# Pacing of the second hot table's staging loads and of the first-layer weight load against the transposes of the first tile

A Trainium2 kernel in raw Bass, reviewed for correctness before it was run.

## The reference

~~~python
import numpy as np
import jax
import jax.numpy as jnp
def _softmax(x, axis=-1):
    return jax.nn.softmax(x, axis=axis)
def _gelu(x):
    return jax.nn.gelu(x, approximate=True)
def _silu(x):
    return jax.nn.silu(x)
def _sigmoid(x):
    return jax.nn.sigmoid(x)
def _layernorm(x, axis=-1, eps=1e-05):
    m = jnp.mean(x, axis=axis, keepdims=True)
    v = jnp.var(x, axis=axis, keepdims=True)
    return (x - m) / jnp.sqrt(v + eps)
def _scatter_add(tgt, idx, src, axis=0):
    return tgt.at[idx].add(src)
def _segment_sum(src, seg, n):
    return jax.ops.segment_sum(src, seg, n)
kernel_name = 'mk_dlrm_tower_d1_rec_r8_4d5736'
def setup_inputs(seed: int=0):
    np.random.seed(seed)
    _w = jnp.asarray
    def _rec_inputs():
        import jax
        import jax.numpy as jnp
        _tk = jax.random.key(seed)
        dense_ctx = jax.random.normal(jax.random.fold_in(_tk, 190), (512, 16), jnp.float32)
        ids = jnp.stack([jax.random.randint(jax.random.fold_in(_tk, 200 + f), (512,), 0, v, jnp.int32) for f, v in enumerate([1250, 1000, 1000, 1250, 1250, 1000, 1000, 12500, 1000, 1000, 1250, 12500, 1000, 1000, 1250, 1000, 1250, 1250, 12500, 1000, 1000, 1250, 1250, 1000, 1000, 1000, 12500, 1000, 12500, 1250, 12500, 1250])], axis=1)
        tbl_0 = 0.05 * jax.random.normal(jax.random.fold_in(_tk, 500 + 0), (1250, 256), jnp.float32)
        tbl_1 = 0.05 * jax.random.normal(jax.random.fold_in(_tk, 500 + 1), (1000, 256), jnp.float32)
        tbl_2 = 0.05 * jax.random.normal(jax.random.fold_in(_tk, 500 + 2), (1000, 256), jnp.float32)
        tbl_3 = 0.05 * jax.random.normal(jax.random.fold_in(_tk, 500 + 3), (1250, 256), jnp.float32)
        tbl_4 = 0.05 * jax.random.normal(jax.random.fold_in(_tk, 500 + 4), (1250, 256), jnp.float32)
        tbl_5 = 0.05 * jax.random.normal(jax.random.fold_in(_tk, 500 + 5), (1000, 256), jnp.float32)
        tbl_6 = 0.05 * jax.random.normal(jax.random.fold_in(_tk, 500 + 6), (1000, 256), jnp.float32)
        tbl_7 = 0.05 * jax.random.normal(jax.random.fold_in(_tk, 500 + 7), (12500, 256), jnp.float32)
        tbl_8 = 0.05 * jax.random.normal(jax.random.fold_in(_tk, 500 + 8), (1000, 256), jnp.float32)
        tbl_9 = 0.05 * jax.random.normal(jax.random.fold_in(_tk, 500 + 9), (1000, 256), jnp.float32)
        tbl_10 = 0.05 * jax.random.normal(jax.random.fold_in(_tk, 500 + 10), (1250, 256), jnp.float32)
        tbl_11 = 0.05 * jax.random.normal(jax.random.fold_in(_tk, 500 + 11), (12500, 256), jnp.float32)
        tbl_12 = 0.05 * jax.random.normal(jax.random.fold_in(_tk, 500 + 12), (1000, 256), jnp.float32)
        tbl_13 = 0.05 * jax.random.normal(jax.random.fold_in(_tk, 500 + 13), (1000, 256), jnp.float32)
        tbl_14 = 0.05 * jax.random.normal(jax.random.fold_in(_tk, 500 + 14), (1250, 256), jnp.float32)
        tbl_15 = 0.05 * jax.random.normal(jax.random.fold_in(_tk, 500 + 15), (1000, 256), jnp.float32)
        tbl_16 = 0.05 * jax.random.normal(jax.random.fold_in(_tk, 500 + 16), (1250, 256), jnp.float32)
        tbl_17 = 0.05 * jax.random.normal(jax.random.fold_in(_tk, 500 + 17), (1250, 256), jnp.float32)
        tbl_18 = 0.05 * jax.random.normal(jax.random.fold_in(_tk, 500 + 18), (12500, 256), jnp.float32)
        tbl_19 = 0.05 * jax.random.normal(jax.random.fold_in(_tk, 500 + 19), (1000, 256), jnp.float32)
        tbl_20 = 0.05 * jax.random.normal(jax.random.fold_in(_tk, 500 + 20), (1000, 256), jnp.float32)
        tbl_21 = 0.05 * jax.random.normal(jax.random.fold_in(_tk, 500 + 21), (1250, 256), jnp.float32)
        tbl_22 = 0.05 * jax.random.normal(jax.random.fold_in(_tk, 500 + 22), (1250, 256), jnp.float32)
        tbl_23 = 0.05 * jax.random.normal(jax.random.fold_in(_tk, 500 + 23), (1000, 256), jnp.float32)
        tbl_24 = 0.05 * jax.random.normal(jax.random.fold_in(_tk, 500 + 24), (1000, 256), jnp.float32)
        tbl_25 = 0.05 * jax.random.normal(jax.random.fold_in(_tk, 500 + 25), (1000, 256), jnp.float32)
        tbl_26 = 0.05 * jax.random.normal(jax.random.fold_in(_tk, 500 + 26), (12500, 256), jnp.float32)
        tbl_27 = 0.05 * jax.random.normal(jax.random.fold_in(_tk, 500 + 27), (1000, 256), jnp.float32)
        tbl_28 = 0.05 * jax.random.normal(jax.random.fold_in(_tk, 500 + 28), (12500, 256), jnp.float32)
        tbl_29 = 0.05 * jax.random.normal(jax.random.fold_in(_tk, 500 + 29), (1250, 256), jnp.float32)
        tbl_30 = 0.05 * jax.random.normal(jax.random.fold_in(_tk, 500 + 30), (12500, 256), jnp.float32)
        tbl_31 = 0.05 * jax.random.normal(jax.random.fold_in(_tk, 500 + 31), (1250, 256), jnp.float32)
        _rk = jax.random.fold_in(_tk, 7)
        W_top1 = 0.0441942 * jax.random.normal(jax.random.fold_in(_tk, 801), (512, 512), jnp.float32)
        W_top2 = 0.0441942 * jax.random.normal(jax.random.fold_in(_tk, 802), (512, 256), jnp.float32)
        W_top3 = 0.0625 * jax.random.normal(jax.random.fold_in(_tk, 803), (256, 1), jnp.float32)
        b_top1 = jnp.zeros((512,), jnp.float32)
        b_top2 = jnp.zeros((256,), jnp.float32)
        return (dense_ctx, ids, tbl_0, tbl_1, tbl_2, tbl_3, tbl_4, tbl_5, tbl_6, tbl_7, tbl_8, tbl_9, tbl_10, tbl_11, tbl_12, tbl_13, tbl_14, tbl_15, tbl_16, tbl_17, tbl_18, tbl_19, tbl_20, tbl_21, tbl_22, tbl_23, tbl_24, tbl_25, tbl_26, tbl_27, tbl_28, tbl_29, tbl_30, tbl_31, W_top1, b_top1, W_top2, b_top2, W_top3)
    dense_ctx, ids, tbl_0, tbl_1, tbl_2, tbl_3, tbl_4, tbl_5, tbl_6, tbl_7, tbl_8, tbl_9, tbl_10, tbl_11, tbl_12, tbl_13, tbl_14, tbl_15, tbl_16, tbl_17, tbl_18, tbl_19, tbl_20, tbl_21, tbl_22, tbl_23, tbl_24, tbl_25, tbl_26, tbl_27, tbl_28, tbl_29, tbl_30, tbl_31, W_top1, b_top1, W_top2, b_top2, W_top3 = _rec_inputs()
    def _L0_rec_setup():
        import jax, jax.numpy as jnp
        import numpy as np
        B, N, D = (1024, 32, 256)
        key = jax.random.key(seed)
        x = jax.random.normal(key, (B, N, D), dtype=jnp.float32)
        return {'x': x}
    _L0_rec_all = _L0_rec_setup()
    _L0_rec_in = {k: v for k, v in _L0_rec_all.items() if k in ()}
    del _L0_rec_all
    return {'dense_ctx': dense_ctx, 'ids': ids, 'tbl_0': tbl_0, 'tbl_1': tbl_1, 'tbl_2': tbl_2, 'tbl_3': tbl_3, 'tbl_4': tbl_4, 'tbl_5': tbl_5, 'tbl_6': tbl_6, 'tbl_7': tbl_7, 'tbl_8': tbl_8, 'tbl_9': tbl_9, 'tbl_10': tbl_10, 'tbl_11': tbl_11, 'tbl_12': tbl_12, 'tbl_13': tbl_13, 'tbl_14': tbl_14, 'tbl_15': tbl_15, 'tbl_16': tbl_16, 'tbl_17': tbl_17, 'tbl_18': tbl_18, 'tbl_19': tbl_19, 'tbl_20': tbl_20, 'tbl_21': tbl_21, 'tbl_22': tbl_22, 'tbl_23': tbl_23, 'tbl_24': tbl_24, 'tbl_25': tbl_25, 'tbl_26': tbl_26, 'tbl_27': tbl_27, 'tbl_28': tbl_28, 'tbl_29': tbl_29, 'tbl_30': tbl_30, 'tbl_31': tbl_31, 'W_top1': W_top1, 'b_top1': b_top1, 'W_top2': W_top2, 'b_top2': b_top2, 'W_top3': W_top3}
def reference(dense_ctx, ids, tbl_0, tbl_1, tbl_2, tbl_3, tbl_4, tbl_5, tbl_6, tbl_7, tbl_8, tbl_9, tbl_10, tbl_11, tbl_12, tbl_13, tbl_14, tbl_15, tbl_16, tbl_17, tbl_18, tbl_19, tbl_20, tbl_21, tbl_22, tbl_23, tbl_24, tbl_25, tbl_26, tbl_27, tbl_28, tbl_29, tbl_30, tbl_31, W_top1, b_top1, W_top2, b_top2, W_top3):
    import jax
    import jax.numpy as jnp
    def _L0_rec_ref(x):
        import jax, jax.numpy as jnp
        import numpy as np
        B, N, D = (1024, 32, 256)
        b, n, d = x.shape
        iu, ju = jnp.triu_indices(n, k=1)
        dots = jnp.einsum('bnd,bmd->bnm', x, x)
        return dots[:, iu, ju]
    e = jnp.stack([tbl_0[ids[:, 0]], tbl_1[ids[:, 1]], tbl_2[ids[:, 2]], tbl_3[ids[:, 3]], tbl_4[ids[:, 4]], tbl_5[ids[:, 5]], tbl_6[ids[:, 6]], tbl_7[ids[:, 7]], tbl_8[ids[:, 8]], tbl_9[ids[:, 9]], tbl_10[ids[:, 10]], tbl_11[ids[:, 11]], tbl_12[ids[:, 12]], tbl_13[ids[:, 13]], tbl_14[ids[:, 14]], tbl_15[ids[:, 15]], tbl_16[ids[:, 16]], tbl_17[ids[:, 17]], tbl_18[ids[:, 18]], tbl_19[ids[:, 19]], tbl_20[ids[:, 20]], tbl_21[ids[:, 21]], tbl_22[ids[:, 22]], tbl_23[ids[:, 23]], tbl_24[ids[:, 24]], tbl_25[ids[:, 25]], tbl_26[ids[:, 26]], tbl_27[ids[:, 27]], tbl_28[ids[:, 28]], tbl_29[ids[:, 29]], tbl_30[ids[:, 30]], tbl_31[ids[:, 31]]], axis=1)
    z = _L0_rec_ref(e)
    z = z.reshape(z.shape[0], -1)
    h = jnp.concatenate([z, dense_ctx], axis=1)
    h = jnp.maximum(h @ W_top1 + b_top1, 0.0)
    h = jnp.maximum(h @ W_top2 + b_top2, 0.0)
    y = h @ W_top3
    return y
_drawn_inputs = setup_inputs
def setup_inputs(seed=0):
    import zlib
    import numpy as np
    out = dict(_drawn_inputs(seed))
    spreads = {'b_top1': (0.0, 0.1), 'b_top2': (0.0, 0.1)}
    factors = {}
    for name, (base, spread) in spreads.items():
        noise = np.random.default_rng([zlib.crc32(name.encode()), seed]).standard_normal(out[name].shape)
        drawn = base * np.exp(spread * noise) if base else spread * noise
        out[name] = jnp.asarray(drawn.astype(out[name].dtype))
    for name, factor in factors.items():
        out[name] = (out[name] * factor).astype(out[name].dtype)
    return out
~~~

## The kernel before

This version passed the check below.

~~~python
from contextlib import ExitStack
import concourse.bass as bass
from concourse import mybir
P = 128
F = 32
D = 256
B = 512
DENSE = 16
H1, H2 = 512, 256
KD = D // P
FH = 2
HOT_ROWS = 1000
HP, HC = 125, 8
HH = HC // 2
UNIT = 32
FS = P // UNIT
SLOTS = F // FS
FX = FS - FH
PAIRS = SLOTS // 2
TILE = 128
TILES = B // TILE
UNITS = TILE // UNIT
HOT_B = B - TILE
EX = P // F
GROUPS = UNIT // EX
QJ = F // EX
N1, N2 = H1 // P, H2 // P
HI, LO = 0, 1
HOT_AFTER = {(0, 1): (0, 0), (0, 2): (0, 1), (2, 3): (1, 0), (3, 3): (1, 1)}
L1_AFTER = {(1, 0): 0, (1, 3): 1, (2, 0): 2, (2, 3): 3}
L2_AFTER, L3_AFTER = (3, 0), (3, 3)
def dlrm_program(nc, tables, row_ids, row_base, hot_ids, hot_row_number, dense_t, identity,
                 w1, b1, w2, b2, w3, y):
    f32, f32r, i32 = mybir.dt.float32, mybir.dt.float32r, mybir.dt.int32
    ACT = mybir.ActivationFunctionType
    ALU = mybir.AluOpType
    with ExitStack() as ctx:
        def sb(name, shape, dt=f32):
            return ctx.enter_context(nc.sbuf_tensor(name, shape, dt))
        def ps(name, shape):
            return ctx.enter_context(nc.psum_tensor(name, shape, f32))
        def sem(name):
            return ctx.enter_context(nc.semaphore(name))
        ids_sb = sb("ids_sb", [P, TILES * UNITS * SLOTS], i32)
        base_sb = sb("base_sb", [P, TILES * UNITS * SLOTS], i32)
        row_idx = sb("row_idx", [P, TILES * UNITS * SLOTS], i32)
        tile_idx = sb("tile_idx", [P, UNITS * SLOTS], i32)
        hot_ids_sb = sb("hot_ids_sb", [HP, FH, HOT_B], i32)
        hot_row_sb = sb("hot_row_sb", [HP, HC])
        one_hot = sb("one_hot", [HP, FH, HC, HOT_B], f32r)
        hot_table = sb("hot_table", [HP, FH, 2, HC, D], f32r)
        hot_t = sb("hot_t", [P, KD, HOT_B, FH])
        ident = sb("ident", [P, P])
        emb = sb("emb", [P, UNITS * SLOTS, D])
        emb_t = sb("emb_t", [P, 2, KD, UNIT, F])
        feat = sb("feat", [P, QJ, B])
        dense_sb = sb("dense_sb", [DENSE, B])
        w1_sb = sb("w1_sb", [P, QJ, H1])
        w2_sb = sb("w2_sb", [P, N1, H2])
        w3_sb = sb("w3_sb", [P, N2])
        b1_sb = sb("b1_sb", [P, N1])
        b2_sb = sb("b2_sb", [P, N2])
        h1 = sb("h1", [P, N1, TILE])
        h2 = sb("h2", [P, N2, TILE])
        y_sb = sb("y_sb", [1, B])
        def staged(f, half):
            words = HH * D
            place = w1_sb[0:HP, :, :].rearrange("p a b -> p (a b)")
            return place[:, (2 * f + half) * words:(2 * f + half + 1) * words]
        def hot_part(f, half, part):
            return hot_table[:, f, part, half * HH:(half + 1) * HH, :].rearrange("p k d -> p (k d)")
        tr_ps = [ps(f"tr_ps{i}", [P, KD, UNIT, 2 * FS]) for i in range(2)]
        dots_ps = [ps(f"dots_ps{i}", [P, GROUPS, P]) for i in range(2)]
        top_ps = [ps(f"top_ps{i}", [P, 4, P]) for i in range(2)]
        def hot_ps(c):
            return top_ps[c][:, 0:HOT_B // TILE, :].rearrange("p a b -> p (a b)")
        ids_loaded = sem("ids_loaded")
        hot_row_loaded = sem("hot_row_loaded")
        hot_ids_loaded = sem("hot_ids_loaded")
        table_loaded = [[sem(f"table_loaded{f}_{half}") for half in range(2)] for f in range(FH)]
        ident_loaded = sem("ident_loaded")
        dense_loaded = sem("dense_loaded")
        weights_loaded = sem("weights_loaded")
        idx_based = sem("idx_based")
        idx_ready = sem("idx_ready")
        gathered = [[sem(f"gathered{u}_{p}") for p in range(PAIRS)] for u in range(UNITS)]
        units_begun = sem("units_begun")
        one_hot_ready = sem("one_hot_ready")
        hi_split = sem("hi_split")
        lo_split = sem("lo_split")
        hot_done = sem("hot_done")
        hot_copied = sem("hot_copied")
        hot_in = sem("hot_in")
        transposed = sem("transposed")
        emb_t_ready = sem("emb_t_ready")
        dots_done = sem("dots_done")
        extracted_act = sem("extracted_act")
        extracted_dve = sem("extracted_dve")
        feat_cleared = sem("feat_cleared")
        l1_done = sem("l1_done")
        h1_ready = sem("h1_ready")
        l2_done = sem("l2_done")
        h2_ready = sem("h2_ready")
        l3_done = sem("l3_done")
        y_ready = sem("y_ready")
        y_stored = sem("y_stored")
        block = ctx.enter_context(nc.Block())
        @block.sync
        def _(sp):
            sp.dma_start(ids_sb[:], row_ids).then_inc(ids_loaded, 16)
            sp.dma_start(base_sb[:], row_base).then_inc(ids_loaded, 16)
            sp.dma_start(hot_row_sb[:], hot_row_number).then_inc(hot_row_loaded, 16)
            sp.dma_start(hot_ids_sb[:].rearrange("p f e -> p (f e)"),
                         hot_ids.partition_broadcast(HP)).then_inc(hot_ids_loaded, 16)
            for f in range(FH):
                if f > 0:
                    sp.wait_ge(transposed, PAIRS)
                first_row = tables.shape[0] - (FH - f) * HOT_ROWS
                table = tables[first_row:first_row + HOT_ROWS, :].rearrange("(p h k) d -> h p (k d)", h=2, k=HH)
                for half in range(2):
                    sp.dma_start(staged(f, half), table[half]).then_inc(table_loaded[f][half], 16)
                if f == 0:
                    sp.dma_start(ident[:], identity).then_inc(ident_loaded, 16)
                    sp.dma_start(dense_sb[:], dense_t).then_inc(dense_loaded, 16)
            sp.dma_start(w2_sb[:], w2).then_inc(weights_loaded, 16)
            sp.dma_start(w3_sb[:], w3).then_inc(weights_loaded, 16)
            sp.dma_start(b1_sb[:], b1).then_inc(weights_loaded, 16)
            sp.dma_start(b2_sb[:], b2).then_inc(weights_loaded, 16)
            sp.wait_ge(lo_split, 2 * FH)
            sp.dma_start(w1_sb[:], w1).then_inc(weights_loaded, 16)
            sp.wait_ge(y_ready, TILES)
            sp.dma_start(y, y_sb[:]).then_inc(y_stored, 16)
            sp.wait_ge(y_stored, 16)
        @block.gpsimd
        def _(pool):
            def gathers_of(u, t_first):
                return SLOTS if t_first or u % 2 == 0 else SLOTS - 1
            def gather_tile(t, t_first):
                for u in range(UNITS):
                    pool.wait_ge(idx_ready, t * UNITS + u + 1)
                    if not t_first:
                        pool.wait_ge(transposed, ((t - 1) * UNITS + u + 1) * PAIRS)
                    pool.sem_inc(units_begun, 1)
                    for s in range(gathers_of(u, t_first)):
                        slot = u * SLOTS + s
                        nc.gpsimd.indirect_dma_start(
                            emb[:, slot, :], None, tables,
                            bass.IndirectOffsetOnAxis(tile_idx[:, slot:slot + 1], 0),
                        ).then_inc(gathered[u][s // 2], 16)
            gather_tile(0, True)
            with pool.Fori(1, TILES) as t:
                gather_tile(t, False)
        @block.tensor
        def _(pe):
            def select_hot(f, c):
                pe.wait_ge(one_hot_ready, f + 1)
                if f > 0:
                    pe.wait_ge(hot_copied, (f - 1) * KD + c + 1)
                for half in range(2):
                    pe.wait_ge(lo_split, 2 * f + half + 1)
                    for part in (HI, LO):
                        for k in range(half * HH, (half + 1) * HH):
                            last = nc.tensor.matmul(hot_ps(c), hot_table[:, f, part, k, c * P:(c + 1) * P],
                                                    one_hot[:, f, k, :], start=(part == HI and k == 0),
                                                    stop=(part == LO and k == HC - 1))
                last.then_inc(hot_done, 1)
            def transpose_pair(t, u, p, t_first):
                slots = [2 * p, 2 * p + 1]
                if u % 2 == 1 and p == PAIRS - 1:
                    pe.wait_ge(gathered[u][p], 16 * t + 32)
                    slots = slots if t_first else slots[:1]
                else:
                    pe.wait_ge(gathered[u][p], 32 * t + 32)
                if not t_first or u > 0 or p >= 2:
                    pe.wait_ge(emb_t_ready, (t * UNITS + u) * PAIRS + p - 1)
                for s in slots:
                    for c in range(KD):
                        last = nc.tensor.transpose(tr_ps[p % 2][:, c, :, (s % 2) * FS:(s % 2 + 1) * FS],
                                                   emb[:, u * SLOTS + s, c * P:(c + 1) * P], ident[:])
                last.then_inc(transposed, 1)
            def products(n, u, half, hot, ps_used=True):
                if half == 0:
                    pe.wait_ge(emb_t_ready, (n + 1) * PAIRS)
                    if hot:
                        pe.wait_ge(hot_in, n - UNITS + 1)
                    if ps_used:
                        pe.wait_ge(extracted_act, n - 1)
                        pe.wait_ge(extracted_dve, n - 1)
                for g in range(half * GROUPS // 2, (half + 1) * GROUPS // 2):
                    for c in range(KD):
                        operand = emb_t[:, u % 2, c, g * EX:(g + 1) * EX, :].rearrange("p e f -> p (e f)")
                        last = nc.tensor.matmul(dots_ps[u % 2][:, g, :], operand, operand,
                                                start=(c == 0), stop=(c == KD - 1))
                if half == 1:
                    last.then_inc(dots_done, 1)
            def layer1(t, n, relu_before):
                if n == 0:
                    pe.wait_ge(extracted_act, (t + 1) * UNITS)
                    pe.wait_ge(extracted_dve, (t + 1) * UNITS)
                if relu_before:
                    pe.wait_ge(h1_ready, t * N1 + n - 1)
                for j in range(QJ):
                    last = nc.tensor.matmul(top_ps[n % 2][:, n // 2, 0:TILE], w1_sb[:, j, n * P:(n + 1) * P],
                                            feat[:, j, bass.ds(t * TILE, TILE)],
                                            start=(j == 0), stop=(j == QJ - 1))
                last.then_inc(l1_done, 1)
            def layer2(t):
                pe.wait_ge(h1_ready, (t + 1) * N1)
                for n in range(N2):
                    for k in range(N1):
                        last = nc.tensor.matmul(top_ps[n % 2][:, 2, 0:TILE], w2_sb[:, k, n * P:(n + 1) * P],
                                                h1[:, k, :], start=(k == 0), stop=(k == N1 - 1))
                    last.then_inc(l2_done, 1)
            def layer3(t):
                pe.wait_ge(h2_ready, (t + 1) * N2)
                for k in range(N2):
                    last = nc.tensor.matmul(top_ps[0][0:1, 3, 0:TILE], w3_sb[:, k:k + 1], h2[:, k, :],
                                            start=(k == 0), stop=(k == N2 - 1))
                last.then_inc(l3_done, 1)
            def unit(t, u, t_first, hot_before):
                for p in range(PAIRS):
                    transpose_pair(t, u, p, t_first)
                    if p in (1, 2) and not (t_first and u == 0):
                        products(t * UNITS + u - 1, (u - 1) % UNITS, p - 1, hot_before, not t_first or u > 2)
                    if t_first:
                        if (u, p) in HOT_AFTER:
                            select_hot(*HOT_AFTER[u, p])
                    else:
                        if (u, p) in L1_AFTER:
                            m = L1_AFTER[u, p]
                            layer1(t - 1, m, m >= 2)
                        if (u, p) == L2_AFTER:
                            layer2(t - 1)
                        if (u, p) == L3_AFTER:
                            layer3(t - 1)
            pe.wait_ge(ident_loaded, 16)
            for u in range(UNITS):
                unit(0, u, True, False)
            pe.wait_ge(weights_loaded, 5 * 16)
            for u in range(UNITS):
                unit(1, u, False, u > 0)
            with pe.Fori(2, TILES) as t:
                for u in range(UNITS):
                    unit(t, u, False, True)
            for half in range(2):
                products(TILES * UNITS - 1, UNITS - 1, half, True)
            for n in range(N1):
                layer1(TILES - 1, n, n >= 2)
            layer2(TILES - 1)
            layer3(TILES - 1)
        def blocks_out(t, u, e):
            for q in range(EX):
                first = 1 if q == 0 else 0
                src = dots_ps[u % 2][e * F:(e + 1) * F, :, e * F + q * QJ + first:e * F + (q + 1) * QJ]
                dst = feat[q * F:(q + 1) * F, first:QJ, bass.ds(t * TILE + u * UNIT, UNIT)]
                yield dst.rearrange("i j (g e) -> i g j e", e=EX)[:, :, :, e], src
        def pair_copies(u, p, t_first):
            def place(unit, s0, s1):
                return emb_t[:, unit, :, :, s0:s1].rearrange("p c e f -> p (c e) f")
            def rows(s0, s1):
                return tr_ps[p % 2][:, :, :, s0:s1].rearrange("p c e f -> p (c e) f")
            s0 = 2 * p * FS
            if p < PAIRS - 1 or t_first:
                return [(place(u % 2, s0, s0 + 2 * FS), rows(0, 2 * FS))]
            if u % 2 == 1:
                return [(place(1, s0, s0 + FS), rows(0, FS))]
            return [(place(0, s0, s0 + FS + FX), rows(0, FS + FX)),
                    (place(1, s0 + FS, s0 + FS + FX), rows(FS + FX, 2 * FS))]
        @block.scalar
        def _(act):
            def split_table(f, *halves):
                for half in halves or range(2):
                    act.wait_ge(table_loaded[f][half], 16)
                    nc.scalar.copy(hot_part(f, half, HI), staged(f, half)).then_inc(hi_split, 1)
            def copy_transposed(t, u, p, t_first):
                act.wait_ge(transposed, (t * UNITS + u) * PAIRS + p + 1)
                for dst, src in pair_copies(u, p, t_first):
                    last = nc.scalar.copy(dst, src)
                last.then_inc(emb_t_ready, 1)
            def extract(n, t, u):
                act.wait_ge(dots_done, n + 1)
                for e in range(EX // 2, EX):
                    for dst, src in blocks_out(t, u, e):
                        last = nc.scalar.copy(dst, src)
                last.then_inc(extracted_act, 1)
            def relu1(t, n):
                act.wait_ge(l1_done, t * N1 + n + 1)
                nc.scalar.activation(h1[:, n, :], top_ps[n % 2][:, n // 2, 0:TILE], ACT.Relu,
                                     bias=b1_sb[:, n:n + 1]).then_inc(h1_ready, 1)
            def relu2(t):
                for n in range(N2):
                    act.wait_ge(l2_done, t * N2 + n + 1)
                    nc.scalar.activation(h2[:, n, :], top_ps[n % 2][:, 2, 0:TILE], ACT.Relu,
                                         bias=b2_sb[:, n:n + 1]).then_inc(h2_ready, 1)
            def copy_y(t):
                act.wait_ge(l3_done, t + 1)
                nc.scalar.copy(y_sb[:, bass.ds(t * TILE, TILE)], top_ps[0][0:1, 3, 0:TILE]).then_inc(y_ready, 1)
            def unit(t, u, t_first):
                for p in range(PAIRS):
                    copy_transposed(t, u, p, t_first)
                    if p == 2 and not (t_first and u == 0):
                        extract(t * UNITS + u - 1, t if u > 0 else t - 1, (u - 1) % UNITS)
                    if t_first:
                        if (u, p) == (0, 0):
                            split_table(0)
                        if u == 1 and p >= 2:
                            split_table(1, p - 2)
                    else:
                        if (u, p) in L1_AFTER:
                            relu1(t - 1, L1_AFTER[u, p])
                        if (u, p) == L2_AFTER:
                            relu2(t - 1)
                        if (u, p) == L3_AFTER:
                            copy_y(t - 1)
            for u in range(UNITS):
                unit(0, u, True)
            act.wait_ge(weights_loaded, 5 * 16)
            with act.Fori(1, TILES) as t:
                for u in range(UNITS):
                    unit(t, u, False)
            extract(TILES * UNITS - 1, TILES - 1, UNITS - 1)
            for n in range(N1):
                relu1(TILES - 1, n)
            relu2(TILES - 1)
            copy_y(TILES - 1)
        @block.vector
        def _(dve):
            def refill_indices(t, u):
                nc.vector.tensor_copy(tile_idx[:, u * SLOTS:(u + 1) * SLOTS],
                                      row_idx[:, bass.ds((t * UNITS + u) * SLOTS, SLOTS)]).then_inc(idx_ready, 1)
            def build_one_hot(f):
                for k in range(HC):
                    last = nc.vector.tensor_scalar(one_hot[:, f, k, :], hot_ids_sb[:, f, :],
                                                   hot_row_sb[:, k:k + 1], None, ALU.is_equal)
                last.then_inc(one_hot_ready, 1)
            def split_table(f):
                for half in range(2):
                    dve.wait_ge(hi_split, 2 * f + half + 1)
                    nc.vector.tensor_tensor(hot_part(f, half, LO), staged(f, half),
                                            hot_part(f, half, HI).bitcast(f32), ALU.subtract).then_inc(lo_split, 1)
            def copy_hot(f, c):
                dve.wait_ge(hot_done, f * KD + c + 1)
                nc.vector.tensor_copy(hot_t[:, c, :, f], hot_ps(c)).then_inc(hot_copied, 1)
            def copy_hot_in(t, u):
                dve.wait_ge(transposed, (t * UNITS + u) * PAIRS + 1)
                nc.vector.tensor_copy(emb_t[:, u % 2, :, :, F - FH:F],
                                      hot_t[:, :, bass.ds((t - 1) * TILE + u * UNIT, UNIT), :]).then_inc(hot_in, 1)
            def extract(n, t, u):
                dve.wait_ge(dots_done, n + 1)
                for e in range(EX // 2):
                    for dst, src in blocks_out(t, u, e):
                        last = nc.vector.tensor_copy(dst, src)
                last.then_inc(extracted_dve, 1)
            def unit(t, u, t_first, more):
                if not t_first:
                    copy_hot_in(t, u)
                if not (t_first and u == 0):
                    extract(t * UNITS + u - 1, t if u > 0 else t - 1, (u - 1) % UNITS)
                if t_first:
                    for f, c in (HOT_AFTER[key] for key in sorted(HOT_AFTER) if key[0] == u):
                        copy_hot(f, c)
                if more:
                    dve.wait_ge(transposed, (t * UNITS + u + 1) * PAIRS)
                    refill_indices(t + 1, u)
            nc.vector.memset(feat[0:F, 0, :], 0.0).then_inc(feat_cleared, 1)
            dve.wait_ge(ids_loaded, 32)
            nc.vector.tensor_tensor(row_idx[:], ids_sb[:], base_sb[:], ALU.add).then_inc(idx_based, 1)
            dve.wait_ge(idx_based, 1)
            for u in range(UNITS):
                refill_indices(0, u)
            dve.wait_ge(hot_row_loaded, 16)
            dve.wait_ge(hot_ids_loaded, 16)
            for f in range(FH):
                build_one_hot(f)
                split_table(f)
                if f == 0:
                    dve.wait_ge(dense_loaded, 16)
                    dve.wait_ge(feat_cleared, 1)
                    nc.vector.tensor_copy(feat[0:DENSE, 0, :], dense_sb[:])
            for u in range(UNITS):
                unit(0, u, True, True)
            dve.wait_ge(hot_copied, FH * KD)
            with dve.Fori(1, TILES - 1) as t:
                for u in range(UNITS):
                    unit(t, u, False, True)
            for u in range(UNITS):
                unit(TILES - 1, u, False, False)
            extract(TILES * UNITS - 1, TILES - 1, UNITS - 1)
def kernel(**inputs):
    import numpy as np
    import concourse.bacc as bacc
    from concourse.bass_utils import run_bass_kernel_spmd
    tables = [np.asarray(inputs[f"tbl_{f}"]) for f in range(F)]
    hot = [f for f in range(F) if tables[f].shape[0] == HOT_ROWS][:FH]
    order = np.array([f for f in range(F) if f not in hot] + hot)
    ids = np.asarray(inputs["ids"])
    slots, examples = np.zeros((2, P, TILES, UNITS, SLOTS), np.int64)
    for t in range(TILES):
        for u in range(UNITS):
            unit = t * TILE + u * UNIT + np.arange(UNIT)
            for s in range(SLOTS):
                slots[:, t, u, s] = np.tile(s * FS + np.arange(FS), UNIT)
                examples[:, t, u, s] = np.repeat(unit, FS)
            if t > 0 and u % 2 == 0:
                slots[:, t, u, SLOTS - 1] = np.tile(F - FS + np.arange(FX), 2 * UNIT)
                examples[:, t, u, SLOTS - 1] = np.repeat(np.stack([unit, unit + UNIT], axis=1).reshape(-1), FX)
    slots, examples = slots.reshape(P, -1), examples.reshape(P, -1)
    starts = np.cumsum([0] + [tables[f].shape[0] for f in order[:-1]]).astype(np.int32)
    w_top1 = np.asarray(inputs["W_top1"])
    pairs = F * (F - 1) // 2
    lower, upper = np.sort(np.argsort(order)[np.stack(np.triu_indices(F, k=1))], axis=0)
    w1 = np.zeros((EX, F, QJ, H1), w_top1.dtype)
    w1[upper // QJ, lower, upper % QJ] = w_top1[:pairs]
    w1[0, :DENSE, 0] = w_top1[pairs:]
    def chunks(w, n):
        return np.ascontiguousarray(np.asarray(w).reshape(n, P, -1).transpose(1, 0, 2))
    arrays = {
        "tables": np.concatenate([tables[f] for f in order], axis=0),
        "row_ids": ids[examples, order[slots]],
        "row_base": starts[slots],
        "hot_ids": ids[TILE:, hot].T.reshape(-1),
        "hot_row_number": np.arange(HOT_ROWS, dtype=np.float32).reshape(HP, HC),
        "dense_t": np.ascontiguousarray(np.asarray(inputs["dense_ctx"]).T),
        "identity": np.eye(P, dtype=np.float32),
        "w1": w1.reshape(P, QJ, H1),
        "b1": chunks(inputs["b_top1"], N1)[:, :, 0],
        "w2": chunks(inputs["W_top2"], N1),
        "b2": chunks(inputs["b_top2"], N2)[:, :, 0],
        "w3": chunks(inputs["W_top3"], N2)[:, :, 0],
    }
    arrays = {name: np.ascontiguousarray(a) for name, a in arrays.items()}
    nc = bacc.Bacc("TRN2", target_bir_lowering=False, num_devices=1)
    aps = {name: nc.dram_tensor(name, a.shape, mybir.dt.from_np(a.dtype), kind="ExternalInput").ap()
           for name, a in arrays.items()}
    y = nc.dram_tensor("y", (1, B), mybir.dt.float32, kind="ExternalOutput").ap()
    dlrm_program(nc, y=y, **aps)
    result = run_bass_kernel_spmd(nc, [arrays], core_ids=[0])
    return result.results[0]["y"].reshape(B, 1)
~~~

## The change

The change spreads the large SP-queue loads over the first tile so that they compete less with the embedding gathers. The second half of the second hot table now waits for two more transposed pairs. `w1` arrives as `QJ` slices of 512 columns, each released by one further transposed pair, instead of as one 2 MiB transfer. The consumers of the weights wait for the new total through `WEIGHT_LOADS`.

~~~diff
--- before.py
+++ after.py
@@ -103,8 +103,9 @@
         h2_ready = sem("h2_ready")
         l3_done = sem("l3_done")
         y_ready = sem("y_ready")
         y_stored = sem("y_stored")
+        WEIGHT_LOADS = QJ + 4
         block = ctx.enter_context(nc.Block())
         @block.sync
         def _(sp):
             sp.dma_start(ids_sb[:], row_ids).then_inc(ids_loaded, 16)
@@ -112,13 +113,13 @@
             sp.dma_start(hot_row_sb[:], hot_row_number).then_inc(hot_row_loaded, 16)
             sp.dma_start(hot_ids_sb[:].rearrange("p f e -> p (f e)"),
                          hot_ids.partition_broadcast(HP)).then_inc(hot_ids_loaded, 16)
             for f in range(FH):
-                if f > 0:
-                    sp.wait_ge(transposed, PAIRS)
                 first_row = tables.shape[0] - (FH - f) * HOT_ROWS
                 table = tables[first_row:first_row + HOT_ROWS, :].rearrange("(p h k) d -> h p (k d)", h=2, k=HH)
                 for half in range(2):
+                    if f > 0:
+                        sp.wait_ge(transposed, PAIRS + 2 * half)
                     sp.dma_start(staged(f, half), table[half]).then_inc(table_loaded[f][half], 16)
                 if f == 0:
                     sp.dma_start(ident[:], identity).then_inc(ident_loaded, 16)
                     sp.dma_start(dense_sb[:], dense_t).then_inc(dense_loaded, 16)
@@ -126,9 +127,11 @@
             sp.dma_start(w3_sb[:], w3).then_inc(weights_loaded, 16)
             sp.dma_start(b1_sb[:], b1).then_inc(weights_loaded, 16)
             sp.dma_start(b2_sb[:], b2).then_inc(weights_loaded, 16)
             sp.wait_ge(lo_split, 2 * FH)
-            sp.dma_start(w1_sb[:], w1).then_inc(weights_loaded, 16)
+            for j in range(QJ):
+                sp.wait_ge(transposed, 2 * PAIRS + j)
+                sp.dma_start(w1_sb[:, j, :], w1[:, j, :]).then_inc(weights_loaded, 16)
             sp.wait_ge(y_ready, TILES)
             sp.dma_start(y, y_sb[:]).then_inc(y_stored, 16)
             sp.wait_ge(y_stored, 16)
         @block.gpsimd
@@ -235,9 +238,9 @@
                             layer3(t - 1)
             pe.wait_ge(ident_loaded, 16)
             for u in range(UNITS):
                 unit(0, u, True, False)
-            pe.wait_ge(weights_loaded, 5 * 16)
+            pe.wait_ge(weights_loaded, WEIGHT_LOADS * 16)
             for u in range(UNITS):
                 unit(1, u, False, u > 0)
             with pe.Fori(2, TILES) as t:
                 for u in range(UNITS):
@@ -313,9 +316,9 @@
                         if (u, p) == L3_AFTER:
                             copy_y(t - 1)
             for u in range(UNITS):
                 unit(0, u, True)
-            act.wait_ge(weights_loaded, 5 * 16)
+            act.wait_ge(weights_loaded, WEIGHT_LOADS * 16)
             with act.Fori(1, TILES) as t:
                 for u in range(UNITS):
                     unit(t, u, False)
             extract(TILES * UNITS - 1, TILES - 1, UNITS - 1)
~~~

## The check

The check is the build for the chip, then a run in the instruction-level simulator with its race detector on. The run must end, and the outputs must be finite and agree with the reference within bounds. The ways it can end:

A. it passes
B. a data race: two accesses to the same memory (SBUF, PSUM or DRAM) that nothing orders, a PSUM bank conflict among them
C. a semaphore race: a wait that different increments can meet, or an increment or clear that is not ordered with a wait and can change what the wait sees
D. deadlock or hang: instructions wait on each other for ever, whether the build finds the cycle, the simulator stops, or the run times out
E. NaN or inf turns up in an output or on the way
F. wrong values: finite, but they differ from the reference by more than the check allows
G. a read of memory that was never written or still holds another tile's data, or an access out of bounds
H. the build refuses the kernel: no space, an operand or instruction that the hardware rules do not allow, or a check of the builder such as low-precision accumulation
I. the chip stops the program with an error

## The review, before the run

The diff adds waits on SP, cuts one DMA into eight and raises two thresholds. No ordering is removed, so a circular wait or a wrong count is the first thing to look for.

**Count on `weights_loaded`.** The increments come from `w2`, `w3`, `b1`, `b2` and eight `w1` slices: 12 × 16 = 192. `WEIGHT_LOADS = QJ + 4` is 12, so PE and ACT wait for exactly the total. No subset of increments can meet that wait, although all the DMAs share the semaphore. These are the only two waits on it, and both were changed.

**Staging of the second table (f = 1).**
- SP waits for `transposed` 4 and then 6. The sixth increment is PE's pair (1,1).
- To get there PE needs the identity, the gathers of units 0 and 1, `emb_t_ready` up to 4, and `select_hot(0, *)`, which uses only the first table.
- ACT asks for `table_loaded[1][0]` after copying pair (1,2) and for `table_loaded[1][1]` after pair (1,3). By then `transposed` is at least 7 and 8, so SP has already been released.
- DVE sits in `split_table(1)` meanwhile. PE first needs DVE's later work at (2,3) (`hot_copied`) and at (3,1) (`extracted_dve`), both past this point.

**The `w1` slices, the place that deserves the least trust.** After `sp.wait_ge(lo_split, 2 * FH)`, SP waits for `2 * PAIRS + j`, which is 8 to 15. PE makes 16 increments in tile 0 before it waits for the weights, so 15 is reached at pair (3,2).
- Pair (3,2) needs `emb_t_ready` 13, which ACT supplies from copies that do not wait for weights.
- `select_hot(1, 0)` after (2,3) needs `lo_split` 4 and `hot_copied` 1. Both follow from staging loads that SP issued before any `w1` slice.
- `products(2, ...)` at (3,1) needs `extracted_act` and `extracted_dve` at 1. ACT does that extract at (1,2) and DVE in its unit 1.
- ACT waits for weights only after `unit(0, 3, True)`, which contains the last of its tile-0 copies. DVE never waits for weights.

No cycle closes. An off-by-one would bite only if a threshold exceeded 16, and the largest is 15.

**Reuse of `w1_sb`.** `staged(f, half)` takes four disjoint ranges of 1024 words out of 4096, so the f = 1 loads never overlap the f = 0 ranges. ACT reads each range and raises `hi_split`. DVE waits for that, reads the same range and raises `lo_split`. SP waits for `lo_split` 4 before any slice, so all staging writes and reads are ordered before every slice, not only the first. Each slice writes its own 512 columns. PE reads them in `layer1`, which runs only after the wait for 192.

**`transposed` as a release.** Only PE increments it, once per pair and in program order. It is never cleared and SP uses `wait_ge`, so PE running ahead is harmless. For these loads it only paces; safety rests on `lo_split`.

**Shapes and bounds.** `w1[:, j, :]` and `w1_sb[:, j, :]` are both [128, 512] f32, with 2 KiB runs in DRAM and SBUF. The eight values of j cover all of `w1_sb`, padded zeros included, so `layer1` reads nothing unwritten. No cast is involved, so a DMA from SP is allowed. SBUF and PSUM allocation are unchanged.

**Untouched.** Gathers, index refills, PSUM bank use, loop counts, the f32r split of the hot tables and the store of `y` are as in the version that passed. The arithmetic is identical.

Chances: A 95%, B 1%, C 1%, D 1%, E 0.3%, F 0.5%, G 0.4%, H 0.7%, I 0.1%.

Forecast: A

## The result

The version passed the check.

## Which parts matter

Each of these was run through the same check:

- the change without its part at lines 130 to 130 (from `sp.dma_start(w1_sb[:], w1).then_inc(weights_loaded, 16)`) of the kernel before: deadlocked ("DeadlockException: Deadlock detected! / simulate(): machine quiescent with 5 timeline(s) still parked — deadlock: /   core 0 I-1246: parked on SemWait { wait: SyncWait { sync_type: semaphore, id: 109, ant_name: Some("weights_loaded"), wait_mode: sem_ge_imm, wait_value: Some(192), wait_reg: None }, receive_overhead_ns: 4 }")
- the change without its part at lines 239 to 239 (from `pe.wait_ge(weights_loaded, 5 * 16)`) of the kernel before: failed with a semaphore race ("SemaphoreRace: PE (I-563) waits for semaphore $109 weights_loaded >= 80, which can be met by SP (I-64) (incremented it to 16), SP (I-65) (incremented it to 32), SP (I-66) (incremented it to 48), SP (I-67) (incremented it to 64), SP (I-70) (incremented it to 80) and also by SP (I-76) (incremented it to 128), SP (I-78) (incremented it to 144), SP (I-80) (incremented it to 160), SP (I-82) (incremented it to 176), SP (I-84) (incremented it to 192): on hardware the wait may pass after either.")
- the change without its part at lines 317 to 317 (from `act.wait_ge(weights_loaded, 5 * 16)`) of the kernel before: failed with a semaphore race ("SemaphoreRace: Activation (I-1261) waits for semaphore $109 weights_loaded >= 80, which can be met by SP (I-64) (incremented it to 16), SP (I-65) (incremented it to 32), SP (I-66) (incremented it to 48), SP (I-67) (incremented it to 64), SP (I-70) (incremented it to 80) and also by SP (I-76) (incremented it to 128), SP (I-78) (incremented it to 144), SP (I-80) (incremented it to 160), SP (I-82) (incremented it to 176), SP (I-84) (incremented it to 192): on hardware the wait may pass after either.")

## Why

The change holds because the new total on `weights_loaded` is exact, and because the new pacing waits ask for nothing that lies behind them.

**The count on `weights_loaded`.** SP issues `w2`, `w3`, `b1`, `b2` and `QJ` = 8 slices of `w1`, each with `then_inc(weights_loaded, 16)`. That makes 12 × 16 = 192, and `WEIGHT_LOADS = QJ + 4` makes both waits ask for 192. A wait for everything issued can be met only when every load has completed. Three runs decide this part.

- With PE's wait left at `5 * 16`, the check reports a semaphore race. The message lists the increments to 16, 32, 48, 64 and 80 and also those to 128 through 192. By count, the fifth increment belongs to slice j = 0 and the one to 192 to slice j = 7. At 80, PE could reach `layer1` with slices still missing. The message omits the increments to 96 and 112 and does not say why.
- With ACT's wait left at `5 * 16`, the same race is reported for Activation. ACT does not read the `w1` slices (of `w1_sb` it reads only the staged tables, in tile 0), but it reads `b1_sb` and `b2_sb`, whose loads share the semaphore. So the partial wait is unsound there too.
- With the single `w1` load kept and both waits at 192, the program deadlocks. In code order PE and ACT wait for the weights after tile 0. SP issues only five loads on `weights_loaded`, worth 80, and goes on to `sp.wait_ge(y_ready, TILES)`. `y_ready` is raised by `copy_y`, which comes after ACT's weight wait. The message prints one of the five parked timelines, at `wait_value: Some(192)`.

So the slices and both thresholds stand or fall together.

**Pacing of the slices.** SP waits for `2 * PAIRS + j`, which is 8 to 15. PE raises `transposed` `UNITS * PAIRS` = 16 times in tile 0 before its weight wait, and 15 is reached at pair (3,2). ACT's tile-0 copies and DVE's tile-0 work come before any weight wait, so PE can get there. A threshold above 16 would put SP behind PE's wait and PE behind SP's slice (not run).

**Pacing of the second staging load.** The second half waits for `PAIRS + 2 * half` = 6. ACT needs that half in `split_table(1, 1)`, after copying pair (1,3), when `transposed` is at least 8. With ACT held there, `emb_t_ready` stands at 8. PE could still finish pairs (2,0) and (2,1), then would stop at (2,2), which needs 9. `transposed` can therefore reach 10 without this load, and a threshold of 11 would close a cycle (not run).

**Reuse of `w1_sb`.** Its 8 × 512 words per partition hold the four staged ranges of 1024 words. `sp.wait_ge(lo_split, 2 * FH)` stands before the slice loop, so all eight slices follow the last DVE read of the staging data. DVE's read itself follows ACT's through `hi_split`. For slices j = 0 to 4 the `transposed` waits, 8 to 12, would not give this order. Moving or dropping the `lo_split` wait was not run.

**Not settled.** No run removes a `transposed` wait alone, so none shows what the pacing contributes or whether it saves time. By the code it is not needed for correctness.

## On a chip

The pass does not show whether the pacing and the eight smaller loads are faster on a chip; no timing is shown. The wait for the full 192 should carry over: the Trainium skill's page "DMA: Bandwidth & Descriptors" says a DMA's increments arrive in parts from several engines, so only the full total means that all data has landed. Agreement of the float32r selection with the reference on a chip rests on nothing shown.

## The review in hindsight

The forecast was right. The deciding step was the count: "12 × 16 = 192", followed by "No subset of increments can meet that wait". Two of the runs with a part left out fail exactly where that property is lost, and the third deadlocks because the loads no longer add up to 192. The check that both waits on the semaphore were changed was equally needed, since either one left at 80 fails alone.

The review gave least trust to the `transposed` thresholds of the slices. No run tests those separately; the failures shown all come from the total. Its trace of pairs (2,3), (3,1) and (3,2) does close the cycle question from the code, and the pass agrees with it. For the staging load it showed that SP is released in time without giving the margin. That limit is tighter than for the slices: 10 against 16.

## What to carry to other kernels

When one DMA is split into several on a shared semaphore, recount the total and recheck every wait on it, on every engine. A wait below the total, with nothing that holds the remaining loads back until the counted ones have landed, can be met by different subsets of loads, and was reported here as a semaphore race; a wait above all that is ever issued deadlocks. The skill's DMA page advises one semaphore per transfer in flight, while the version that passed here keeps one and waits for everything the semaphore will ever count.
